# A change to a kernel

A Trainium2 kernel in raw Bass. Each change is traced through the code before it is run; then its result is given, and at the end why.

## The inputs

From the reference program:

~~~python
kernel_name = 'mk_macaron_d1_jaxref_r8_7ffc76'
~~~

The reference program's inputs, by name, type and shape:

~~~text
L0_attn_up_x: float32 [4, 1024, 128]
L0_attn_W_up: float32 [128, 256]
L0_attn_b_up: float32 [256]
L0_attn_conv_w: float32 [128, 3]
L0_attn_conv_b: float32 [128]
L0_attn_W_delta: float32 [128, 128]
L0_attn_b_delta: float32 [128]
L0_attn_W_B: float32 [128, 64]
L0_attn_b_B: float32 [64]
L0_attn_W_C: float32 [128, 64]
L0_attn_b_C: float32 [64]
L0_attn_A_log: float32 [128, 64]
L0_attn_D_skip: float32 [128]
L0_attn_W_down: float32 [128, 128]
L0_attn_b_down: float32 [128]
L0_ffn_gate_w: float32 [64, 128]
L0_ffn_gate_bias: float32 [64]
L0_ffn_Wg: float32 [64, 88, 128]
L0_ffn_Wu: float32 [64, 88, 128]
L0_ffn_Wd: float32 [64, 128, 88]
L0_ffn_Sg: float32 [176, 128]
L0_ffn_Su: float32 [176, 128]
L0_ffn_Sd: float32 [128, 176]
~~~

## The kernel

This version passes the check below. Parts that the changes do not touch are left out, as marked.

~~~python
from contextlib import ExitStack
import concourse.bass as bass
from concourse import mybir
F32 = mybir.dt.float32
F16 = mybir.dt.float16
ALU = mybir.AluOpType
ACT = mybir.ActivationFunctionType
AX_X = mybir.AxisListType.X
ds = bass.ds
P = 128
BATCH, SEQ = 4, 1024
TOKENS = BATCH * SEQ
BLK = 512
NBLK = TOKENS // BLK
HALVES = SEQ // BLK
SUB = BLK // P
HSLOTS = 4
HLAG = 3
# ... lines 19 to 27 stand in the diff
PER_GROUP = EXPERTS // GROUPS
ROUTED_ROWS = EXPERTS * INNER
ROWS = ROUTED_ROWS + SHARED
ROUTED_TILES = ROUTED_ROWS // P
TILES = -(-ROWS // P)
LAST = ROWS - (TILES - 1) * P
ROUTED_SCALE = 2.5
EPS = 1e-5
WS = 64.0
PAD = 1e30
GONE = -1e30
GPAD = GROUPS + KEEP_GROUPS
# ... lines 40 to 46 stand in the diff
            return ctx.enter_context(nc.sbuf_tensor(name, shape, dt))
        def sem(name):
            return ctx.enter_context(nc.semaphore(name))
        x = sb("x", [P, TOKENS])
# ... lines 51 to 57 stand in the diff
        F4 = sb("F4", [P, TOKENS])
        xh = F1[:, :].bitcast(F16)
        rwt = F2[:, :].bitcast(F16)
        delta = F1
        left, dx = F2, F2
        normed, conv_x = F3, F3
        gate = F4
        bs = sb("b_halves", [P, TOKENS], F16)
        cs = sb("c_halves", [P, TOKENS], F16)
        arena = sb("arena", [P, (4 + SLOTS) * SEQ])
        silu_g = [arena[:, k * BLK:(k + 1) * BLK] for k in range(2)]
        prod = [arena[:, (2 + k) * BLK:(3 + k) * BLK] for k in range(2)]
        hid = [arena[:, (4 + k) * BLK:(5 + k) * BLK] for k in range(2)]
        halves = arena[:, 6 * BLK:(6 + HSLOTS + TILES - ROUTED_TILES) * BLK].bitcast(F16)
# ... lines 72 to 92 stand in the diff
        cent, sq, xn = [cf[:, k * BLK:(k + 1) * BLK] for k in range(3)]
        sqs = [cf[:, k * BLK:(k + 1) * BLK] for k in range(2)]
        expo, score, choice, rest = [bf[:, k * NE:(k + 1) * NE] for k in range(4)]
# ... lines 96 to 111 stand in the diff
        s_aneg = sem("a_neg_ready")
        s_out = sem("out_stored")
        s_mean, s_cent, s_sq, s_var, s_rstd, s_rstd_ps, s_xn = map(sem, (
            "mean_ready", "centred", "squared", "var_ready", "rstd_ready", "rstd_spread", "normed"))
        m_mean, m_cent, m_sq, m_var, m_newton, m_rstd, m_rstd_ps, m_norm = map(sem, (
            "m_mean_ready", "m_centred", "m_squared", "m_var_ready", "m_newton_chain", "m_rstd_ready",
            "m_rstd_spread", "m_normed"))
        s_xhi, s_xlo = sem("x_high"), sem("x_low")
        s_logit, s_expo, s_rwp, s_rwt_ps, s_rwt = map(sem, (
            "logits_ready", "exp_ready", "routing_ready", "routing_transposed", "routing_stored"))
        s_vec = sem("vector_chain")
        s_g, s_u, s_rw, s_silu, s_prod, s_hid, s_hhi, s_hlo, s_dn, s_xadd = map(sem, (
            "gate_rows", "up_rows", "weight_rows", "silu_ready", "product_ready", "hidden_ready",
            "hidden_high", "hidden_low", "down_done", "x_updated"))
        s_l, s_r, s_lsb, s_gate, s_conv, s_x1, s_zd, s_zb, s_zc, s_abs, s_e, s_sp, s_rel, s_dl, s_dxs, \
            s_bh, s_ch, s_bl = map(sem, (
                "left_rows", "right_rows", "left_stored", "gate_stored", "conv_ready", "conv_x_ready",
                "delta_rows", "b_rows", "c_rows", "abs_ready", "exp_abs_ready", "log1p_ready", "relu_ready",
# ... lines 130 to 135 stand in the diff
        s_mix, s_xmix = sem("mixer_rows"), sem("x_mixed")
# ... lines 137 to 143 stand in the diff
        chunks = []
        for w, src, n in ((wg, wg_in, ROWS // 3), (wu, wu_in, ROWS // 3), (wd, wd_in, (TILES - 1) * P // 3)):
            for c in range(3):
                chunks.append((w, c * n, n, src[:, c * n:(c + 1) * n], P))
        chunks.append((wd, (TILES - 1) * P, P, wd_last, LAST))
        stage_of = [(F3, 0), (F3, 2048), (F4, 0), (F4, 2048)]
        def stage(c):
            buf, at = stage_of[c % 4]
# ... lines 152 to 175 stand in the diff
        def _(pe):
            for s in (s_dn, s_yacc, m_var):
                pe.sem_inc(s, CREDIT[s])
            def mm(dst, lhsT, rhs, start=True, stop=True):
                return pe.matmul(dst, lhsT, rhs, start=start, stop=stop)
            def column_of_rstd(t):
# ... lines 182 to 192 stand in the diff
                    for t in range(SUB):
                        i = mm(bank[:, 7, t * P:(t + 1) * P], column_of_rstd(t), eye[:, :])
                    i.then_inc(s_rstd_ps, 1)
                if place == AT_LOGITS:
                    pe.wait_ge(s_xn, r + 1)
                    for t in range(SUB):
                        i = mm(bank[:, 7, t * EXPERTS:(t + 1) * EXPERTS], xn[:, t * P:(t + 1) * P], gate_w_sb[:, :])
                    i.then_inc(s_logit, 1)
                if place == PREP:
# ... lines 202 to 214 stand in the diff
                    wh, wl = w[0][:, ds(j * P, P)], w[1][:, ds(j * P, P)]
                    mm(dst, wh, hi, True, False)
                    mm(dst, wh, lo, False, False)
                    return mm(dst, wl, hi, False, True)
                pe.wait_ge(s_silu, u + 1)
# ... lines 220 to 222 left out
            def down(j, u, slot, start=False, stop=False):
                pe.wait_ge(s_hlo, done(s_hlo, u))
                wh, wl = wd[0][:, ds(j * P, P)], wd[1][:, ds(j * P, P)]
                mm(bank[:, 6, :], wh, hid_hi[slot], start, False)
                mm(bank[:, 6, :], wh, hid_lo[slot], False, False)
# ... lines 228 to 233 stand in the diff
                base = layer * NBLK * TILES
                def tiles(blk, last=False):
                    u = base + blk * TILES
                    def step(q, j, k, start=False):
                        rows(blk, q + j, u + q + j, j % 2)
                        d = q + j - HLAG
                        if start:
                            pe.wait_ge(s_xadd, layer * NBLK + blk + 1)
# ... lines 242 to 254 left out
                    for k in range(HLAG):
                        if not last:
                            if k == 0:
                                weight_rows(blk + 1, layer * NBLK + blk + 1)
                                pe.wait_ge(s_xlo, done(s_xlo, layer * NBLK + blk + 1))
# ... lines 260 to 264 left out
                pe.wait_ge(s_xlo, done(s_xlo, layer * NBLK))
                for k in range(HLAG):
                    rows(0, k, base + k, k % 2)
                with pe.Fori(0, NBLK - 1) as blk:
                    tiles(blk)
                tiles(NBLK - 1, last=True)
            def mixer():
# ... lines 272 to 286 stand in the diff
                for n in range(NBLK):
                    pe.wait_ge(m_norm, n + 1)
                    for t in range(SUB):
                        i = mm(bank[:, 4 + n % 2, t * P:(t + 1) * P], column_of_rstd(n * SUB + t), eye[:, :])
                    i.then_inc(m_rstd_ps, 1)
                pe.wait_ge(m_norm, done(m_norm, NBLK - 1))
                with pe.Fori(0, BATCH) as b:
                    for h in range(HALVES):
                        n = b * HALVES + h
                        src = normed[:, ds(b * SEQ + h * BLK, BLK)]
                        pe.wait_ge(s_lsb, n + 1)
                        mm(bank[:, h, :], w_up_sb[:, 0:P], src).then_inc(s_l, 1)
                        pe.wait_ge(s_gate, n + 1)
                        mm(bank[:, 2 + h, :], w_up_sb[:, P:2 * P], src).then_inc(s_r, 1)
                pe.wait_ge(s_lsb, done(s_lsb, NBLK - 1))
                pe.wait_ge(s_gate, done(s_gate, NBLK - 1))
                with pe.Fori(0, BATCH) as b:
                    for h in range(HALVES):
                        n = b * HALVES + h
# ... lines 306 to 358 stand in the diff
                        pe.wait_ge(s_xmix, b * HALVES + h + 1)
                        mm(bank[:, h, :], w_down_sb[:, :], gate[:, ds(b * SEQ + h * BLK, BLK)]).then_inc(s_mix, 1)
            pe.wait_ge(s_x, 64)
            pe.wait_ge(s_small, SMALL)
            pe.wait_ge(s_const, NCONST)
            ffn(0)
            pe.wait_ge(s_xadd, NBLK + 1)
            mixer()
            pe.wait_ge(s_xmix, 2 + NBLK)
            ffn(1)
        @block.scalar
        def _(act):
            for s in (s_silu, s_lsb, s_gate, s_rel, s_crow, s_x1):
                act.sem_inc(s, CREDIT[s])
            def prepare(place, blk, r):
                if place == AT_SQUARE:
                    act.wait_ge(s_cent, r + 1)
                    act.activation(sq, cent, ACT.Square).then_inc(s_sq, 1)
                if place == AT_TANH:
                    act.wait_ge(s_xn, r + 1)
                    act.activation(xh[:, ds(blk * BLK, BLK)], xn, ACT.Copy).then_inc(s_xhi, 1)
                    act.wait_ge(s_logit, r + 1)
                    act.activation(expo, bank[:, 7, 0:NE], ACT.Tanh, scale=0.5).then_inc(s_expo, 1)
# ... lines 382 to 385 left out
            def silu(u, k):
                act.wait_ge(s_g, u + 1)
                act.wait_ge(s_prod, u + 1)
                act.activation(silu_g[k], bank[:, k, :], ACT.Silu, scale=1.0 / WS).then_inc(s_silu, 1)
            def high(u, k, slot):
                act.wait_ge(s_hid, done(s_hid, u))
                act.wait_ge(s_dn, u + 1)
                act.activation(hid_hi[slot], hid[k], ACT.Copy).then_inc(s_hhi, 1)
            def ffn(layer):
# ... lines 395 to 397 left out
                if layer == 0:
                    for c, (w, at, n, src, rows) in enumerate(chunks):
                        act.wait_ge(s_stage[c % 4], 16 * (c // 4 + 1))
                        act.activation(w[0][0:rows, at:at + n], stage(c), ACT.Copy, scale=WS).then_inc(s_whi, 1)
                base = layer * NBLK * TILES
# ... lines 403 to 423 left out
            def mixer():
                with act.Fori(0, NBLK // 2) as n:
                    for k in range(2):
                        act.wait_ge(m_cent, done(m_cent, 2 * n + k))
                        act.wait_ge(m_var, 2 * n + k + 1)
                        act.activation(sqs[k], normed[:, ds((2 * n + k) * BLK, BLK)], ACT.Square).then_inc(m_sq, 1)
                act.wait_ge(s_pad, 1)
                with act.Fori(0, BATCH) as b:
                    for h in range(HALVES):
                        n = b * HALVES + h
                        act.wait_ge(s_l, n + 1)
                        act.activation(left[:, ds(b * (SEQ + TAPS - 1) + TAPS - 1 + h * BLK, BLK)], bank[:, h, :],
                                       ACT.Identity, bias=vecs[:, V_UPL:V_UPL + 1]).then_inc(s_lsb, 1)
                    for h in range(HALVES):
                        n = b * HALVES + h
                        act.wait_ge(s_r, n + 1)
# ... lines 440 to 446 stand in the diff
                with act.Fori(0, BATCH) as b:
                    for h in range(HALVES):
                        n = b * HALVES + h
                        bias = vecs[:, V_DELTA:V_DELTA + 1]
                        at = b * SEQ + h * BLK
                        act.wait_ge(s_zd, n + 1)
                        act.wait_ge(s_dl, n + 1)
                        act.activation(decay[0][:, 0:BLK], bank[:, h, :], ACT.Abs, bias=bias).then_inc(s_abs, 1)
                        act.wait_ge(s_abs, n + 1)
                        act.activation(decay[0][:, 0:BLK], decay[0][:, 0:BLK], ACT.Exp, scale=-1.0).then_inc(s_e, 1)
                        act.wait_ge(s_e, n + 1)
                        act.activation(decay[0][:, 0:BLK], decay[0][:, 0:BLK], ACT.Ln, bias=1.0).then_inc(s_sp, 1)
                        act.activation(decay[1][:, 0:BLK], bank[:, h, :], ACT.Relu, bias=bias).then_inc(s_rel, 1)
                        act.wait_ge(s_zb, n + 1)
                        act.activation(bs[:, ds(at, BLK)], bank[:, 2 + h, :], ACT.Identity,
                                       bias=vecs[:, V_B:V_B + 1]).then_inc(s_bh, 1)
                        act.wait_ge(s_zc, n + 1)
                        act.activation(cs[:, ds(at, BLK)], bank[:, 4 + h, :], ACT.Identity,
# ... lines 465 to 483 stand in the diff
            mixer()
            ffn(1)
        @block.vector
        def _(dve):
            for s in (s_vec, m_cent, m_norm, s_prod, s_hid, s_xadd, s_bl, s_dl, s_scan, s_skip, s_xmix):
# ... lines 489 to 502 left out
            def prepare(place, blk, r):
                if place == AT_CENT:
                    dve.wait_ge(s_mean, r + 1)
                    dve.tensor_tensor(cent, x[:, ds(blk * BLK, BLK)], bank[:, 7, :], ALU.subtract).then_inc(s_cent, 1)
                if place == AT_NORM:
                    dve.wait_ge(s_rstd_ps, r + 1)
                    dve.wait_ge(s_xlo, r + 1)
                    dve.tensor_tensor(xn, cent, bank[:, 7, :], ALU.mult).then_inc(s_xn, 1)
                for first, count, at, places in ((0, NEWTON_STEPS, AT_NEWTON, AT_SPREAD - AT_NEWTON),
                                                 (NEWTON_STEPS, ROUTE_STEPS, AT_ROUTE, PREP - AT_ROUTE)):
                    if at <= place < at + places:
                        lo = first + count * (place - at) // places
                        hi = first + count * (place - at + 1) // places
                        chain(r, lo, hi)
            def chain(r, lo, hi):
# ... lines 518 to 529 left out
                def tt(o, a, b, op):
                    chained(lambda: dve.tensor_tensor(o, a, b, op))
# ... lines 532 to 542 left out
                cg = choice.rearrange("p (g e) -> p g e", g=NG)
# ... lines 544 to 549 left out
                for w in (2, 1):
                    tt(n2[:, :, 0:w], h4[:, :, 0:w], h4[:, :, w:2 * w], ALU.min)
                    tt(m2[:, :, 0:w], l4[:, :, 0:w], l4[:, :, w:2 * w], ALU.max)
                    tt(h4[:, :, 0:w], h4[:, :, 0:w], h4[:, :, w:2 * w], ALU.max)
                    tt(l4[:, :, 0:w], n2[:, :, 0:w], m2[:, :, 0:w], ALU.max)
                tt(gscore[:, :, 0:GROUPS], h4[:, :, 0].rearrange("p (t g) -> p t g", t=SUB),
# ... lines 556 to 564 stand in the diff
                tt(rest, rest, choice, ALU.not_equal)
                tt(score, score, rest, ALU.mult)
                chained(lambda: dve.tensor_reduce(denom[:, :], s3, AX_X, ALU.add))
                chained(lambda: dve.tensor_scalar(denom[:, :], denom[:, :], 1e-20, 1.0 / (ROUTED_SCALE * WS),
                                                  ALU.add, ALU.mult))
# ... lines 570 to 574 left out
                for last, ready in ((NEWTON_STEPS, s_rstd), (CHAIN, s_rwp)):
                    if lo < last <= hi:
                        dve.wait_ge(s_vec, r * CHAIN + last + 1)
                        dve.sem_inc(ready, 1)
            def hidden(u, k, block=None, routed=True):
                dve.wait_ge(s_silu, done(s_silu, u))
# ... lines 581 to 583 left out
                dve.wait_ge(s_prod, done(s_prod, u))
                dve.wait_ge(s_hlo, u + 1)
                if block is not None:
                    dve.wait_ge(s_rw, block + 1)
                if routed:
                    dve.tensor_tensor(hid[k], prod[k], bank[:, 4, :], ALU.mult).then_inc(s_hid, 1)
                else:
                    dve.tensor_scalar(hid[k], prod[k], WS, None, ALU.mult).then_inc(s_hid, 1)
            def ffn(layer):
                for place in range(PREP + 1):
                    prepare(place, 0, layer * NBLK)
                if layer == 0:
                    for c, (w, at, n, src, rows) in enumerate(chunks):
                        dve.wait_ge(s_whi, c + 1)
                        dve.scalar_tensor_tensor(w[1][0:rows, at:at + n], stage(c), WS, w[0][0:rows, at:at + n],
                                                 ALU.mult, ALU.subtract).then_inc(s_split, 1)
                base = layer * NBLK * TILES
                def tiles(blk, last=False):
# ... lines 602 to 614 left out
                    dve.wait_ge(s_dn, done(s_dn, u + TILES - 1))
                    xb = x[:, ds(blk * BLK, BLK)]
                    dve.scalar_tensor_tensor(xb, bank[:, 6, :], 0.5 / (WS * WS), xb, ALU.mult, ALU.add)\
                        .then_inc(s_xadd, 1)
# ... lines 619 to 623 left out
            def mixer():
                lp = left[:, :].rearrange("p (b t) -> p b t", b=BATCH)
                dve.memset(lp[:, :, 0:TAPS - 1], 0.0).then_inc(s_pad, 1)
                with dve.Fori(0, NBLK // 2) as n:
                    for k in range(2):
                        at = ds((2 * n + k) * BLK, BLK)
                        dve.wait_ge(m_mean, 2 * n + k + 1)
                        dve.tensor_tensor(normed[:, at], x[:, at], bank[:, k, :], ALU.subtract).then_inc(m_cent, 1)
# ... lines 632 to 636 left out
                dve.wait_ge(m_var, done(m_var, NBLK - 1))
                newton(chained, bank[:, 2, 0:NBLK * SUB], NBLK * SUB)
                dve.sem_inc(m_rstd, 1)
                for n in range(NBLK):
                    at = slice(n * BLK, (n + 1) * BLK)
                    dve.wait_ge(m_rstd_ps, n + 1)
                    dve.tensor_tensor(normed[:, at], normed[:, at], bank[:, 4 + n % 2, :], ALU.mult).then_inc(m_norm, 1)
                dve.wait_ge(s_pad, 1)
                with dve.Fori(0, BATCH) as b:
# ... lines 646 to 657 stand in the diff
                    for h in range(HALVES):
                        n = b * HALVES + h
                        at = b * SEQ + h * BLK
                        dve.wait_ge(s_rel, done(s_rel, n))
                        dve.tensor_tensor(delta[:, ds(at, BLK)], decay[0][:, 0:BLK], decay[1][:, 0:BLK], ALU.add)\
                            .then_inc(s_dl, 1)
                        dve.wait_ge(s_dl, done(s_dl, n))
                        dve.tensor_tensor(dx[:, ds(at, BLK)], delta[:, ds(at, BLK)], conv_x[:, ds(at, BLK)], ALU.mult)\
                            .then_inc(s_dxs, 1)
                        low = slice(STATE, P)
                        for dst, hi_done, bk, v in ((bs, s_bh, 2, V_B), (cs, s_ch, 4, V_C)):
                            part = dst[low, ds(at, BLK)]
# ... lines 670 to 711 stand in the diff
                        dve.wait_ge(s_mix, n + 1)
                        dve.scalar_tensor_tensor(xb, bank[:, h, :], vecs[:, V_DOWN:V_DOWN + 1], xb, ALU.add, ALU.add)\
                            .then_inc(s_xmix, 1)
            dve.wait_ge(s_x, 64)
            dve.wait_ge(s_small, SMALL)
            dve.wait_ge(s_const, NCONST)
            ffn(0)
            mixer()
            ffn(1)
        @block.gpsimd
        def _(pool):
            pool.sem_inc(s_xlo, CREDIT[s_xlo])
            pool.sem_inc(s_hlo, CREDIT[s_hlo])
            pool.sem_inc(s_term, CREDIT[s_term])
            pool.memset(mean_w[:, :], 1.0 / P).then_inc(s_const, 1)
            pool.memset(gscore[:, :, GROUPS:], PAD).then_inc(s_const, 1)
# ... lines 728 to 731 left out
            def ffn(layer):
# ... lines 733 to 736 left out
                base = layer * NBLK * TILES
# ... lines 738 to 751 left out
                    for j in range(ROUTED_TILES, TILES):
                        low(u + j, j % 2, HSLOTS + j - ROUTED_TILES)
                prepare(0, layer * NBLK)
                with pool.Fori(0, NBLK - 1) as blk:
# ... lines 756 to 767 stand in the diff
    import numpy as np
    import concourse.bacc as bacc
    from concourse.bass_utils import run_bass_kernel_spmd as run
    a = {k.split("_", 2)[2]: np.asarray(v) for k, v in inputs.items()}
    pairs = INNER // 2
    rows = lambda w: w.reshape(EXPERTS, pairs, 2, P).transpose(1, 0, 2, 3).reshape(-1, P)
    h = P
    col = lambda v: v.reshape(P, 1)
    twice = lambda v: np.concatenate([v, v], axis=-1)
# ... lines 777 to 783 stand in the diff
        "w_delta": a["W_delta"],
        "w_b2": twice(a["W_B"]),
        "w_c2": twice(a["W_C"]),
        "w_down": a["W_down"],
# ... lines 788 to 794 stand in the diff
        "wu_in": np.concatenate([rows(a["Wu"]), a["Su"]], axis=0).T,
# ... lines 796 to 802 stand in the diff
    arrays = {k: np.ascontiguousarray(v) for k, v in arrays.items()}
    nc = bacc.Bacc("TRN2", target_bir_lowering=False, num_devices=1)
    args = [nc.dram_tensor(k, v.shape, mybir.dt.from_np(v.dtype), kind="ExternalInput").ap()
            for k, v in arrays.items()]
# ... lines 807 to 810 left out
~~~

## The check

Each version is built for the chip and then run in the instruction-level simulator with its race detector on. The run must end, and the outputs must be finite and agree with the reference within bounds. A version can fail by a data race, a semaphore race, a deadlock, NaN or inf, wrong values, a read of memory that it has not written, or a refusal by the build. The simulator fills memory that was never written with NaN and refuses most reads of bytes that still belong to an earlier tile.

## Change 1, to the kernel above

~~~diff
--- before.py
+++ after.py
@@ -19,9 +19,12 @@
 PREP = 20
 MAGIC = 0x5F3759DF
 NEWTON = 3
+STATE = 64
+CH = P // 2
+PAIRS = STATE // 2
+SCANS = 2 * PAIRS
 SLOTS = 4
 YLAG = 3
-STATE = 64
 TAPS = 3
 EXPERTS, INNER, SHARED = 64, 88, 176
 GROUPS, KEEP_GROUPS, TOPK = 8, 4, 8
@@ -40,7 +43,7 @@
 V_UPL, V_UPR, V_TAP, V_CONV, V_DELTA, V_B, V_C, V_SKIP, V_DOWN = 0, 1, 2, 5, 6, 7, 8, 9, 10
 NVEC = 11
 def macaron(nc, x_in, w_up, w_delta, w_b2, w_c2, w_down, vecs_in, a_log, gate_wt, gate_bias,
-            wg_in, wu_in, wd_in, wd_last, row_of_expert_in, one_hot_in, eye_in, eye16_in, out):
+            wg_in, wu_in, wd_in, wd_last, row_of_expert_in, states_in, fold_in, eye_in, eye16_in, out):
     ctx = ExitStack()
     with ctx:
         def sb(name, shape, dt=F32):
@@ -51,7 +54,7 @@
         wg = [sb(f"wg_{k}", [P, TILES * P], F16) for k in ("high", "low")]
         wu = [sb(f"wu_{k}", [P, TILES * P], F16) for k in ("high", "low")]
         wd = [sb(f"wd_{k}", [P, TILES * P], F16) for k in ("high", "low")]
-        row_of_expert = sb("row_of_expert", [P, P], F16)
+        upper = [[x[:, (2 * k + i) * SEQ:(2 * k + i + 1) * SEQ] for i in range(2)] for k in range(2)]
         F1 = sb("F1", [P, TOKENS])
         F2 = sb("F2", [P, BATCH * (SEQ + TAPS - 1)])
         F3 = sb("F3", [P, TOKENS])
@@ -72,21 +75,19 @@
         hid_hi = [halves[:, 2 * k * BLK:(2 * k + 1) * BLK] for k in range(HSLOTS + TILES - ROUTED_TILES)]
         hid_lo = [halves[:, (2 * k + 1) * BLK:(2 * k + 2) * BLK] for k in range(HSLOTS + TILES - ROUTED_TILES)]
         decay = [arena[:, k * SEQ:(k + 1) * SEQ] for k in range(2)]
-        state = [arena[:, (2 + k) * SEQ:(3 + k) * SEQ] for k in range(2)]
-        term = [arena[:, (4 + k) * SEQ:(5 + k) * SEQ] for k in range(SLOTS)]
-        w_up_sb = sb("w_up_sb", [P, 2 * P])
-        w_delta_sb = sb("w_delta_sb", [P, P])
-        w_b_sb = sb("w_b_sb", [P, P])
-        w_c_sb = sb("w_c_sb", [P, P])
+        c_row = [arena[:, (2 + k) * SEQ:(3 + k) * SEQ] for k in range(2)]
+        state = [arena[:, (4 + k) * SEQ:(5 + k) * SEQ] for k in range(SLOTS)]
+        w_up_sb, w_delta_sb, w_b_sb, w_c_sb = [state[-1][:, lo * P:hi * P] for lo, hi in ((0, 2), (2, 3), (3, 4), (4, 5))]
         w_down_sb = sb("w_down_sb", [P, P])
         vecs = sb("vecs", [P, NVEC])
         a_neg = sb("a_neg", [P, STATE])
         gate_w_sb = sb("gate_w_sb", [P, EXPERTS])
         gate_b_sb = sb("gate_b_sb", [P, EXPERTS])
-        one_hot = sb("one_hot", [P, STATE], F16)
+        states_sb = sb("states_sb", [P, STATE * CH], F16)
+        fold = sb("fold", [P, 3 * CH])
         eye = sb("eye", [P, P])
-        eye16 = sb("eye16", [P, P], F16)
-        mean_w = sb("mean_w", [P, P])
+        eye16, row_of_expert = [state[2][:, k * P // 2:(k + 1) * P // 2].bitcast(F16) for k in range(2)]
+        mean_w = sb("mean_w", [P, 1])
         NE = SUB * EXPERTS
         NG = SUB * GROUPS
         cf, bf = cs[:, :].bitcast(F32), bs[:, :].bitcast(F32)
@@ -96,16 +97,18 @@
         hi4, lo4 = [bf[:, (4 * NE + k * NG * 4):(4 * NE + (k + 1) * NG * 4)] for k in range(2)]
         mn, ml = [bf[:, (5 * NE + k * NG * 2):(5 * NE + (k + 1) * NG * 2)] for k in range(2)]
         rwp = bs[:, 12 * NE:14 * NE].rearrange("p (t e) -> p t e", t=SUB)
-        top8 = sb("top8", [P, 2, SUB, 8])
+        top8, gleft, gmask = [bf[:, 7 * NE + a:7 * NE + b] for a, b in ((0, 16 * SUB), (16 * SUB, 28 * SUB), (28 * SUB, 36 * SUB))]
+        top8 = top8.rearrange("p (k t e) -> p k t e", k=2, t=SUB)
+        gleft = gleft.rearrange("p (t g) -> p t g", t=SUB)
         gscore = sb("gscore", [P, SUB, GPAD])
-        gleft = sb("gleft", [P, SUB, GPAD])
-        gmask = sb("gmask", [P, NG])
         denom = sb("denom", [P, SUB])
         nt = NBLK * SUB
-        var_t, tmp_t, rstd_t = [sb(f"rstd_{k}", [P, nt]) for k in range(3)]
+        var_t, tmp_t, rstd_t = [bf[:, 7 * NE + 36 * SUB + k * nt:7 * NE + 36 * SUB + (k + 1) * nt] for k in range(3)]
         bank = ctx.enter_context(nc.psum_tensor("bank", [P, 8, BLK], F32))
         s_x = sem("x_loaded")
         s_small = sem("small_loaded")
+        s_states = sem("states_loaded")
+        s_again = sem("tables_loaded_again")
         s_stage = [sem(f"stage_loaded{k}") for k in range(4)]
         s_split = sem("weights_split")
         s_const = sem("constants_set")
@@ -130,6 +133,7 @@
                 "delta_ready", "dx_ready", "b_high", "c_high", "bc_low"))
         s_taps = sem("conv_chain")
         s_pad = sem("left_padded")
+        s_rep, s_back = [sem(f"replicated{k}") for k in range(2)], sem("x_back")
         s_bps, s_cps, s_dec, s_crow, s_dbx, s_scan, s_term, s_yacc, s_skip, s_gated = map(sem, (
             "b_spread", "c_spread", "decay_ready", "c_copied", "dbx_ready", "scan_done", "term_ready",
             "term_added", "y_skip", "gated_ready"))
@@ -137,7 +141,7 @@
         s_pass = sem("passed")
         s_whi = sem("weight_highs_made")
         CREDIT = {s_cent: 1, s_silu: 2, s_prod: 2, s_hid: 2, s_hlo: 2, s_dn: HSLOTS, s_xadd: 1, s_xlo: 1,
-                  s_lsb: 2, s_gate: 2, s_rel: 2, s_bl: 4, s_dl: 1, s_scan: 2, s_crow: 1, s_term: 2,
+                  s_lsb: 2, s_gate: 2, s_rel: 2, s_bl: 4, s_dl: 1, s_scan: 2, s_crow: 1, s_term: 4,
                   s_yacc: SLOTS, s_skip: 1, s_xmix: 2, s_x1: 1, s_vec: 1, m_cent: 2, m_var: 2, m_norm: 2}
         def done(s, i):
             return CREDIT[s] + i + 1
@@ -152,24 +156,51 @@
             return buf[0:chunks[c][4], at:at + chunks[c][2]]
         AT_MEAN, AT_CENT, AT_SQUARE, AT_VAR, AT_NEWTON, AT_SPREAD, AT_NORM, AT_LOGITS, AT_TANH, AT_ROUTE = \
             0, 1, 1, 2, 3, 6, 7, 8, 8, 9
+        REP = 16 * 6
         block = ctx.enter_context(nc.Block())
         @block.sync
         def _(sp):
             for k in range(4):
                 w = TOKENS // 4
                 sp.dma_start(x[:, k * w:(k + 1) * w], x_in[:, k * w:(k + 1) * w]).then_inc(s_x, 16)
-            for dst, src in ((gate_w_sb, gate_wt), (gate_b_sb, gate_bias), (eye16, eye16_in), (vecs, vecs_in),
-                             (a_neg, a_log), (w_up_sb, w_up), (w_delta_sb, w_delta), (w_b_sb, w_b2),
-                             (w_c_sb, w_c2), (w_down_sb, w_down), (one_hot, one_hot_in), (eye, eye_in), (row_of_expert, row_of_expert_in)):
-                sp.dma_start(dst[:, :], src).then_inc(s_small, 16)
+            for dst, src in ((gate_w_sb[:, :], gate_wt), (gate_b_sb[:, :], gate_bias), (eye16, eye16_in),
+                             (eye[:, :], eye_in), (row_of_expert, row_of_expert_in), (vecs[:, :], vecs_in),
+                             (a_neg[:, :], a_log), (fold[:, :], fold_in), (w_down_sb[:, :], w_down),
+                             (w_up_sb, w_up), (w_delta_sb, w_delta), (w_b_sb, w_b2), (w_c_sb, w_c2)):
+                sp.dma_start(dst, src).then_inc(s_small, 16)
             for c, (w, at, n, src, rows) in enumerate(chunks):
                 if c >= 4:
                     sp.wait_ge(s_split, c - 4 + 1)
                 sp.dma_start(stage(c), src).then_inc(s_stage[c % 4], 16)
-            with sp.Fori(0, NBLK) as blk:
-                sp.wait_ge(s_xadd, done(s_xadd, NBLK + blk))
-                sp.dma_start(out[:, ds(blk * BLK, BLK)], x[:, ds(blk * BLK, BLK)]).then_inc(s_out, 16)
+            sp.dma_start(states_sb[:, :], states_in).then_inc(s_states, 16)
+            def store(layer):
+                with sp.Fori(0, NBLK) as blk:
+                    sp.wait_ge(s_xadd, done(s_xadd, layer * NBLK + blk))
+                    sp.dma_start(out[:, ds(blk * BLK, BLK)], x[:, ds(blk * BLK, BLK)]).then_inc(s_out, 16)
+            store(0)
             sp.wait_ge(s_out, 16 * NBLK)
+            up, lo, hi = slice(CH, P), slice(0, CH), slice(CH, P)
+            for b in range(BATCH):
+                at = slice(b * SEQ, (b + 1) * SEQ)
+                sp.wait_ge(s_dxs, HALVES * (b + 1))
+                if b >= 2:
+                    sp.wait_ge(s_scan, done(s_scan, (b - 1) * SCANS - 1))
+                for src, dst in zip((delta, dx), upper[b % 2]):
+                    sp.dma_start(dst[lo, :], src[up, at]).then_inc(s_rep[b % 2], 16)
+                    sp.dma_start(dst[hi, :], src[up, at]).then_inc(s_rep[b % 2], 16)
+                sp.wait_ge(s_rep[b % 2], REP * (b // 2) + 16 * 4)
+                for src in (delta, dx):
+                    sp.dma_start(src[hi, at], src[0:CH, at]).then_inc(s_rep[b % 2], 16)
+            for k in range(2):
+                if k == 1:
+                    sp.wait_ge(s_yacc, done(s_yacc, BATCH * SCANS - 2))
+                    for dst, src in ((eye16, eye16_in), (row_of_expert, row_of_expert_in)):
+                        sp.dma_start(dst, src).then_inc(s_again, 16)
+                sp.wait_ge(s_scan, done(s_scan, (BATCH - 1 + k) * SCANS - 1))
+                part = slice(k * TOKENS // 2, (k + 1) * TOKENS // 2)
+                sp.dma_start(x[:, part], out[:, part]).then_inc(s_back, 16)
+            store(1)
+            sp.wait_ge(s_out, 2 * 16 * NBLK)
         SMALL = 16 * 13
         NCONST = 8
         @block.tensor
@@ -182,11 +213,11 @@
                 return rstd_t[:, t:t + 1].broadcast_to([P, P])
             def prepare(place, blk, r):
                 if place == AT_MEAN:
-                    mm(bank[:, 7, :], mean_w[:, :], x[:, ds(blk * BLK, BLK)]).then_inc(s_mean, 1)
+                    mm(bank[:, 7, :], mean_w[:, :].broadcast_to([P, P]), x[:, ds(blk * BLK, BLK)]).then_inc(s_mean, 1)
                 if place == AT_VAR:
                     pe.wait_ge(s_sq, r + 1)
                     for t in range(SUB):
-                        i = mm(bank[:, 7, t:t + 1], sq[:, t * P:(t + 1) * P], mean_w[:, 0:1])
+                        i = mm(bank[:, 7, t:t + 1], sq[:, t * P:(t + 1) * P], mean_w[:, :])
                     i.then_inc(s_var, 1)
                 if place == AT_SPREAD:
                     pe.wait_ge(s_rstd, r + 1)
@@ -202,13 +233,13 @@
                     pe.wait_ge(s_rwp, r + 1)
                     dst = bank[:, 7, 0:BLK // 2].bitcast(F16)
                     for t in range(SUB):
-                        i = pe.transpose(dst[:, t * P:(t + 1) * P], rwp[:, t, :], eye16[:, :])
+                        i = pe.transpose(dst[:, t * P:(t + 1) * P], rwp[:, t, :], eye16)
                     i.then_inc(s_rwt_ps, 1)
             def weight_rows(blk, n):
                 pe.wait_ge(s_rwt, n + 1)
                 if not (isinstance(n, int) and n == 0):
                     pe.wait_ge(s_hid, done(s_hid, n * TILES - (TILES - ROUTED_TILES) - 1))
-                mm(bank[:, 4, :], row_of_expert[:, :], rwt[:, ds(blk * BLK, BLK)]).then_inc(s_rw, 1)
+                mm(bank[:, 4, :], row_of_expert, rwt[:, ds(blk * BLK, BLK)]).then_inc(s_rw, 1)
             def rows(blk, j, u, k):
                 hi, lo = xh[:, ds(blk * BLK, BLK)], xh[:, ds(blk * BLK + TOKENS, BLK)]
                 def product(dst, w):
@@ -228,6 +259,8 @@
                 mm(bank[:, 6, :], wl, hid_hi[slot], False, stop).then_inc(s_dn, 1)
             def ffn(layer):
                 for place in range(PREP + 1):
+                    if layer == 1 and place == PREP:
+                        pe.wait_ge(s_again, 16 * 2)
                     prepare(place, 0, layer * NBLK)
                 if layer == 0:
                     pe.wait_ge(s_split, len(chunks))
@@ -272,15 +305,15 @@
                 def variance(n, k):
                     pe.wait_ge(m_sq, n + 1)
                     for t in range(SUB):
-                        i = mm(bank[:, 2, ds(n * SUB + t, 1)], sqs[k][:, t * P:(t + 1) * P], mean_w[:, 0:1])
+                        i = mm(bank[:, 2, ds(n * SUB + t, 1)], sqs[k][:, t * P:(t + 1) * P], mean_w[:, :])
                     i.then_inc(m_var, 1)
                 for k in range(2):
-                    mm(bank[:, k, :], mean_w[:, :], x[:, k * BLK:(k + 1) * BLK]).then_inc(m_mean, 1)
+                    mm(bank[:, k, :], mean_w[:, :].broadcast_to([P, P]), x[:, k * BLK:(k + 1) * BLK]).then_inc(m_mean, 1)
                 with pe.Fori(0, NBLK // 2 - 1) as n:
                     for k in range(2):
                         variance(2 * n + k, k)
                         pe.wait_ge(m_cent, 2 * n + k + 3)
-                        mm(bank[:, k, :], mean_w[:, :], x[:, ds((2 * n + k + 2) * BLK, BLK)]).then_inc(m_mean, 1)
+                        mm(bank[:, k, :], mean_w[:, :].broadcast_to([P, P]), x[:, ds((2 * n + k + 2) * BLK, BLK)]).then_inc(m_mean, 1)
                 for k in range(2):
                     variance(NBLK - 2 + k, k)
                 pe.wait_ge(m_rstd, 1)
@@ -306,53 +339,53 @@
                         src = conv_x[:, ds(b * SEQ + h * BLK, BLK)]
                         pe.wait_ge(s_x1, done(s_x1, b))
                         pe.wait_ge(s_rel, n + 1)
-                        mm(bank[:, h, :], w_delta_sb[:, :], src).then_inc(s_zd, 1)
+                        mm(bank[:, h, :], w_delta_sb, src).then_inc(s_zd, 1)
                         pe.wait_ge(s_bl, 2 * n + 1)
-                        mm(bank[:, 2 + h, :], w_b_sb[:, :], src).then_inc(s_zb, 1)
+                        mm(bank[:, 2 + h, :], w_b_sb, src).then_inc(s_zb, 1)
                         pe.wait_ge(s_bl, 2 * n + 2)
-                        mm(bank[:, 4 + h, :], w_c_sb[:, :], src).then_inc(s_zc, 1)
+                        mm(bank[:, 4 + h, :], w_c_sb, src).then_inc(s_zc, 1)
                 pe.wait_ge(s_bl, done(s_bl, 2 * NBLK - 1))
                 pe.wait_ge(s_rel, done(s_rel, NBLK - 1))
-                def pair(b, n, adds):
-                    halves = [(h, *add) for add in adds for h in range(HALVES)]
-                    def add_half():
-                        if not halves:
-                            return
-                        h, base, j, start, stop = halves.pop(0)
-                        if h == 0:
-                            if start:
-                                pe.wait_ge(s_skip, b + 1)
-                            pe.wait_ge(s_term, done(s_term, base + j))
-                        i = mm(bank[:, 6 + h, :], eye[:, :], term[j % SLOTS][:, h * BLK:(h + 1) * BLK], start, stop)
+                def add(u, k, b=None, stop=False):
+                    if b is not None:
+                        pe.wait_ge(s_skip, b + 1)
+                    pe.wait_ge(s_term, done(s_term, u))
+                    to_y = fold[:, CH:] if k % 2 == 0 else fold[:, 0:P]
+                    for h in range(HALVES):
+                        i = mm(bank[:, 6 + h, :], to_y, state[k][:, h * BLK:(h + 1) * BLK], b is not None, stop)
                         if h == HALVES - 1:
                             i.then_inc(s_yacc, 1)
-                    if n is None:
-                        while halves:
-                            add_half()
-                        return
-                    for stack, first, freed, ready in ((bs, 0, s_scan, s_bps), (cs, 4, s_crow, s_cps)):
+                        yield
+                def spread(b, p, stack, first, ready):
+                    sel = states_sb[:, ds(2 * CH * p, 2 * CH)]
+                    for h in range(HALVES):
+                        i = mm(bank[:, first + h, :], sel, stack[:, ds(b * SEQ + h * BLK, BLK)])
+                    i.then_inc(ready, 1)
+                def pair(b, p, k, adds):
+                    n = b * PAIRS + p
+                    halves = [step for one in adds for step in (one,) * HALVES]
+                    pe.wait_ge(s_scan, 2 * n + 1)
+                    spread(b, p, bs, 2 * k, s_bps)
+                    for one in halves[:2]:
+                        next(one)
+                    pe.wait_ge(s_crow, n + 1)
+                    spread(b, p, cs, 4, s_cps)
+                    for one in halves[2:]:
+                        next(one)
+                pe.wait_ge(s_states, 16)
+                for b in range(BATCH):
+                    u = b * SCANS
+                    over = [] if b == 0 else [add(u - YLAG + k, (SLOTS - YLAG + k) % SLOTS, stop=(k == YLAG - 1))
+                                              for k in range(YLAG)]
+                    pair(b, 0, 0, over[:2])
+                    pair(b, 1, 1, over[2:] + [add(u, 0, b)])
+                    with pe.Fori(1, PAIRS // 2) as q:
                         for k in range(2):
-                            at = n[0] + n[1] + k
-                            sel = one_hot[:, ds(at, 1)].broadcast_to([P, P])
-                            pe.wait_ge(freed, b * STATE + at + 1)
-                            for h in range(HALVES):
-                                to = first + h + (2 * k if stack is bs else 0)
-                                i = mm(bank[:, to, :], sel, stack[:, ds(b * SEQ + h * BLK, BLK)])
-                            i.then_inc(ready, 1)
-                            for _ in range({(0, 0): 1, (0, 1): 0, (4, 0): 2, (4, 1): 1}[first, k]):
-                                add_half()
-                def states(b, first=False):
-                    u = b * STATE
-                    over = [] if first else [(u - STATE, STATE - YLAG + k, False, k == YLAG - 1) for k in range(YLAG)]
-                    pair(b, (0, 0), over[:2])
-                    pair(b, (0, 2), over[2:] + [(u, 0, True, False)])
-                    with pe.Fori(1, STATE // SLOTS) as q:
-                        for k in range(0, SLOTS, 2):
-                            pair(b, (SLOTS * q, k), [(u + SLOTS * q, k - YLAG + j, False, False) for j in range(2)])
-                states(0, first=True)
-                with pe.Fori(1, BATCH) as b:
-                    states(b)
-                pair(BATCH, None, [((BATCH - 1) * STATE, STATE - YLAG + k, False, k == YLAG - 1) for k in range(YLAG)])
+                            pair(b, 2 * q + k, k, [add(u + SLOTS * q + 2 * k - YLAG + j, (2 * k - YLAG + j) % SLOTS)
+                                                   for j in range(2)])
+                for k in range(YLAG):
+                    for _ in add(BATCH * SCANS - YLAG + k, (SLOTS - YLAG + k) % SLOTS, stop=(k == YLAG - 1)):
+                        pass
                 with pe.Fori(0, BATCH) as b:
                     for h in range(HALVES):
                         pe.wait_ge(s_gated, b + 1)
@@ -440,7 +473,7 @@
                         act.activation(gate[:, ds(b * SEQ + h * BLK, BLK)], bank[:, 2 + h, :], ACT.Silu,
                                        bias=vecs[:, V_UPR:V_UPR + 1]).then_inc(s_gate, 1)
                     act.wait_ge(s_conv, b + 1)
-                    act.activation(conv_x[:, ds(b * SEQ, SEQ)], state[0], ACT.Silu,
+                    act.activation(conv_x[:, ds(b * SEQ, SEQ)], state[2], ACT.Silu,
                                    bias=vecs[:, V_CONV:V_CONV + 1]).then_inc(s_x1, 1)
                 act.preload_act_table_set("natural_log_exp_and_others")
                 act.activation(a_neg[:, :], a_neg[:, :], ACT.Exp).then_inc(s_aneg, 1)
@@ -465,19 +498,20 @@
                                        bias=vecs[:, V_C:V_C + 1]).then_inc(s_ch, 1)
                 act.wait_ge(s_aneg, 2)
                 act.wait_ge(s_dl, 1 + NBLK)
-                with act.Fori(0, BATCH) as b:
-                    with act.Fori(0, STATE // SLOTS) as q:
-                        for k0 in range(0, SLOTS, 2):
-                            for k in (k0, k0 + 1):
-                                act.wait_ge(s_scan, b * STATE + SLOTS * q + k + 1)
-                                act.activation(decay[k % 2], delta[:, ds(b * SEQ, SEQ)], ACT.Exp,
-                                               scale=a_neg[:, ds(SLOTS * q + k, 1)]).then_inc(s_dec, 1)
-                            for k in (k0, k0 + 1):
-                                u = b * STATE + SLOTS * q + k
-                                act.wait_ge(s_cps, u + 1)
-                                act.wait_ge(s_yacc, u + 1)
-                                act.activation(term[k].rearrange("p (h t) -> p h t", h=HALVES), bank[:, 4:6, :],
-                                               ACT.Copy).then_inc(s_crow, 1)
+                for b in range(BATCH):
+                    parts = (delta[:, b * SEQ:(b + 1) * SEQ], upper[b % 2][0])
+                    act.wait_ge(s_rep[b % 2], REP * (b // 2 + 1))
+                    with act.Fori(0, PAIRS // 2) as q:
+                        for k in range(2):
+                            n = b * PAIRS + 2 * q + k
+                            for c in range(2):
+                                act.wait_ge(s_scan, 2 * n + c + 1)
+                                act.activation(decay[c], parts[c], ACT.Exp,
+                                               scale=a_neg[:, ds(c * PAIRS + 2 * q + k, 1)]).then_inc(s_dec, 1)
+                            act.wait_ge(s_cps, n + 1)
+                            act.wait_ge(s_term, 2 * n + 2)
+                            act.activation(c_row[k].rearrange("p (h t) -> p h t", h=HALVES), bank[:, 4:6, :],
+                                           ACT.Copy).then_inc(s_crow, 1)
             act.wait_ge(s_small, SMALL)
             act.wait_ge(s_const, NCONST)
             ffn(0)
@@ -556,9 +590,9 @@
                    l4[:, :, 0].rearrange("p (t g) -> p t g", t=SUB), ALU.add)
                 each(lambda t: dve.max(top8[:, 0, t, :], gscore[:, t, :]))
                 each(lambda t: dve.match_replace(gleft[:, t, :], top8[:, 0, t, :], gscore[:, t, :], GONE))
-                tt(gmask[:, :].rearrange("p (t g) -> p t g", t=SUB), gscore[:, :, 0:GROUPS],
+                tt(gmask.rearrange("p (t g) -> p t g", t=SUB), gscore[:, :, 0:GROUPS],
                    gleft[:, :, 0:GROUPS], ALU.not_equal)
-                tt(cg, cg, gmask[:, :].unsqueeze(2).broadcast_to([P, NG, PER_GROUP]), ALU.mult)
+                tt(cg, cg, gmask.unsqueeze(2).broadcast_to([P, NG, PER_GROUP]), ALU.mult)
                 at = [slice(t * EXPERTS, (t + 1) * EXPERTS) for t in range(SUB)]
                 each(lambda t: dve.max(top8[:, 1, t, :], choice[:, at[t]]))
                 each(lambda t: dve.match_replace(rest[:, at[t]], top8[:, 1, t, :], choice[:, at[t]], GONE))
@@ -646,12 +680,12 @@
                     tap = [left[:, ds(b * (SEQ + TAPS - 1) + k, SEQ)] for k in range(TAPS)]
                     w = [vecs[:, V_TAP + k:V_TAP + k + 1] for k in range(TAPS)]
                     dve.wait_ge(s_lsb, done(s_lsb, b * HALVES + HALVES - 1))
-                    dve.tensor_scalar(term[0], tap[0], w[0], None, ALU.mult).then_inc(s_taps, 1)
+                    dve.tensor_scalar(state[0], tap[0], w[0], None, ALU.mult).then_inc(s_taps, 1)
                     dve.wait_ge(s_taps, 2 * b + 1)
-                    dve.scalar_tensor_tensor(term[1], tap[1], w[1], term[0], ALU.mult, ALU.add).then_inc(s_taps, 1)
+                    dve.scalar_tensor_tensor(state[1], tap[1], w[1], state[0], ALU.mult, ALU.add).then_inc(s_taps, 1)
                     dve.wait_ge(s_taps, 2 * b + 2)
                     dve.wait_ge(s_x1, b + 1)
-                    dve.scalar_tensor_tensor(state[0], tap[2], w[2], term[1], ALU.mult, ALU.add).then_inc(s_conv, 1)
+                    dve.scalar_tensor_tensor(state[2], tap[2], w[2], state[1], ALU.mult, ALU.add).then_inc(s_conv, 1)
                 dve.wait_ge(s_aneg, 1)
                 dve.tensor_scalar(a_neg[:, :], a_neg[:, :], -1.0, None, ALU.mult).then_inc(s_aneg, 1)
                 with dve.Fori(0, BATCH) as b:
@@ -670,42 +704,45 @@
                             dve.wait_ge(hi_done, n + 1)
                             dve.scalar_tensor_tensor(part, bank[low, bk + h, :], vecs[low, v:v + 1], part,
                                                      ALU.add, ALU.subtract).then_inc(s_bl, 1)
-                dve.wait_ge(s_dxs, NBLK)
                 def split(ap):
                     return ap.rearrange("p (h t) -> p h t", h=HALVES)
-                def pair(b, n):
-                    for k in range(2):
-                        dbx = bank[:, 2 * k:2 * k + 2, :]
-                        dve.wait_ge(s_bps, b * STATE + n + k + 1)
-                        dve.tensor_tensor(dbx, dbx, split(dx[:, ds(b * SEQ, SEQ)]), ALU.mult).then_inc(s_dbx, 1)
-                    for k in range(2):
-                        u = b * STATE + n + k
+                def pair(b, p, k):
+                    n = b * PAIRS + p
+                    parts = (dx[:, b * SEQ:(b + 1) * SEQ], upper[b % 2][1])
+                    pairs_b = bank[:, 2 * k:2 * k + 2, :]
+                    dbx = (bank[:, 2 - 2 * k:4 - 2 * k, :], pairs_b)
+                    dve.wait_ge(s_bps, n + 1)
+                    dve.wait_ge(s_scan, 2 * n + 2)
+                    for c in range(2):
+                        dve.tensor_tensor(dbx[c], pairs_b, split(parts[c]), ALU.mult).then_inc(s_dbx, 1)
+                    for c in range(2):
+                        u = 2 * n + c
                         dve.wait_ge(s_dbx, u + 1)
                         dve.wait_ge(s_dec, u + 1)
-                        dve.wait_ge(s_term, u + 1)
-                        dve.tensor_tensor_scan(state[k], decay[k],
-                                               bank[:, 2 * k:2 * k + 2, :].rearrange("p h t -> p (h t)"),
+                        dve.wait_ge(s_yacc, u + 1)
+                        dve.tensor_tensor_scan(state[2 * k + c], decay[c], dbx[c].rearrange("p h t -> p (h t)"),
                                                0.0, ALU.mult, ALU.add).then_inc(s_scan, 1)
                 def finish(b):
                     at = b * SEQ
-                    dve.wait_ge(s_yacc, done(s_yacc, b * STATE + STATE - 1))
+                    dve.wait_ge(s_yacc, done(s_yacc, b * SCANS + SCANS - 1))
                     dve.scalar_tensor_tensor(split(delta[:, ds(at, SEQ)]), split(conv_x[:, ds(at, SEQ)]),
                                              vecs[:, V_SKIP:V_SKIP + 1], bank[:, 6:8, :], ALU.mult, ALU.add)\
                         .then_inc(s_skip, 1)
                     dve.wait_ge(s_skip, done(s_skip, b))
                     dve.tensor_tensor(gate[:, ds(at, SEQ)], gate[:, ds(at, SEQ)], delta[:, ds(at, SEQ)], ALU.mult)\
                         .then_inc(s_gated, 1)
-                def states(b, first=False):
-                    pair(b, 0)
-                    if not first:
+                for b in range(BATCH):
+                    dve.wait_ge(s_rep[b % 2], REP * (b // 2 + 1))
+                    for k in range(2):
+                        pair(b, k, k)
+                    if b > 0:
                         finish(b - 1)
-                    with dve.Fori(1, STATE // 2) as p:
-                        pair(b, 2 * p)
-                states(0, first=True)
-                with dve.Fori(1, BATCH) as b:
-                    states(b)
+                    with dve.Fori(1, PAIRS // 2) as q:
+                        for k in range(2):
+                            pair(b, 2 * q + k, k)
                 finish(BATCH - 1)
                 with dve.Fori(0, BATCH) as b:
+                    dve.wait_ge(s_back, 8 * b + 16)
                     for h in range(HALVES):
                         n = b * HALVES + h
                         xb = x[:, ds(b * SEQ + h * BLK, BLK)]
@@ -756,12 +793,12 @@
                     tiles(blk)
                 tiles(NBLK - 1, last=True)
             ffn(0)
-            with pool.Fori(0, BATCH * STATE // SLOTS) as q:
+            with pool.Fori(0, BATCH * SCANS // SLOTS) as q:
                 for k in range(SLOTS):
                     u = SLOTS * q + k
+                    pool.wait_ge(s_crow, done(s_crow, 2 * q + k // 2))
                     pool.wait_ge(s_scan, done(s_scan, u))
-                    pool.wait_ge(s_crow, done(s_crow, u))
-                    pool.tensor_tensor(term[k], state[k % 2], term[k], ALU.mult).then_inc(s_term, 1)
+                    pool.tensor_tensor(state[k], state[k], c_row[k // 2], ALU.mult).then_inc(s_term, 1)
             ffn(1)
 _OUT = (P, TOKENS)
 def kernel(**inputs):
@@ -777,7 +814,7 @@
     wd_rows = np.concatenate([rows(a["Wd"].transpose(0, 2, 1)), a["Sd"].T], axis=0)
     full = (TILES - 1) * P
     row_of_expert = np.repeat(np.eye(EXPERTS, dtype=np.float16), 2, axis=1)
-    one_hot = np.eye(STATE, dtype=np.float16)
+    states = np.repeat(np.eye(STATE, dtype=np.float16), CH, axis=1)
     arrays = {
         "x_in": a["up_x"].reshape(TOKENS, P).T,
         "w_up": a["W_up"],
@@ -788,7 +825,7 @@
         "vecs_in": np.concatenate([col(a["b_up"][:P]), col(a["b_up"][P:]), a["conv_w"], col(a["conv_b"]),
                                    col(a["b_delta"]), col(twice(a["b_B"])), col(twice(a["b_C"])),
                                    col(a["D_skip"]), col(a["b_down"])], axis=1),
-        "a_log": a["A_log"],
+        "a_log": a["A_log"].reshape(2, CH, PAIRS, 2).transpose(3, 1, 0, 2).reshape(P, STATE),
         "gate_wt": a["gate_w"].T,
         "gate_bias": np.broadcast_to(a["gate_bias"], (P, EXPERTS)),
         "wg_in": np.concatenate([rows(a["Wg"]), a["Sg"]], axis=0).T,
@@ -796,7 +833,9 @@
         "wd_in": wd_rows[:full].reshape(TILES - 1, P, h).transpose(1, 0, 2).reshape(P, full),
         "wd_last": wd_rows[full:],
         "row_of_expert_in": np.concatenate([row_of_expert, row_of_expert], axis=0),
-        "one_hot_in": np.concatenate([one_hot, one_hot], axis=0),
+        "states_in": np.concatenate([states, states], axis=0),
+        "fold_in": np.concatenate([np.zeros((P, CH)), np.tile(np.eye(CH), (2, 1)), np.zeros((P, CH))],
+                                  axis=1).astype(np.float32),
         "eye_in": np.eye(P, dtype=np.float32),
         "eye16_in": np.eye(P, dtype=np.float16),
     }
~~~

### Trace

1. Hunks in order.
- Constants: CH=64, PAIRS=32, SCANS=64. The argument list takes `states_in, fold_in`.
- `upper` is four SEQ-wide views over `x`. `c_row` and four `state` slots divide the arena. `w_up_sb`..`w_c_sb` become views of `state[3]`; `eye16` and `row_of_expert` become views of `state[2]`. `mean_w` shrinks to [P,1]; routing and rstd scratch move into `bf`.
- New semaphores are `s_states`, `s_again`, `s_rep[2]` and `s_back`. The `s_term` credit becomes 4.
- sync: `store(0)`, replication into `upper`, reload of tables and of `x`, `store(1)`.
- PE: broadcast `mean_w`, selector matmuls over `states_sb`, `fold` adds into banks 6-7.
- ACT: two decays per pair, and the C copy into `c_row`.
- DVE: conv through `state[0..2]`, paired products and scans, the final update gated by `s_back`.
- pool: in-place `state[k]` times `c_row`. Host: matching tables.

2. Does it still fit? Bytes per partition:
- x 16384, weights 6*11776=70656, F1+F3+F4 49152, F2 16416, bs+cs 16384, arena 32768: 201760.
- states_sb 8192, fold 768, w_down 512, eye 512, a_neg, gate_w and gate_b 768, gscore 192, vecs 44, denom 16, mean_w 4: 11008.
- The total is 212768 against about 208 KiB. The margin is small, and rounding the three odd sizes to 32 adds 64. It likely fits.

3. Do the `bf` views overrun? 7*NE=1792, plus 36*SUB=144 gives 1936, plus 3*32 gives 2032, under 2048. `rwp` ends at f16 column 14*NE, which is `bf` column 1792, so there is no overlap. `rstd_t` is last read by the PE before `m_rstd_ps`; `bs` is overwritten by ACT only after the conv path, which follows `m_norm`.

4. Are the tables inside `state[2]` and `state[3]` intact during ffn(0)? `halves` ends at (6+4+2)*BLK = 6*SEQ; `state[2]` starts at 6*SEQ. They are. Conv writes `state[2]` after DVE's last `s_xadd`, which follows the PE's readers. `state[3]` is first scanned at u=3, after all delta, B and C matmuls.
The reload waits `s_yacc, done(s_yacc, BATCH * SCANS - 2)`, covering u=254, the last user of slot 2. The PE waits `s_again` 32 before the layer-1 transpose. This place is closed.

5. Is replication ordered? For b=0 sync waits `s_dxs` 2, sends four DMAs, waits `s_rep[0]` 64, then sends two more, reaching 96=REP. For b=2 the wait is 96+64=160, with `s_scan` at 2+64, so batch 0's scans are done. ACT and DVE wait 96, then 192. Each threshold equals every increment issued so far, so partial DMA counts cannot satisfy it.
`x` is overwritten only after `s_out` 128, so `out` holds the ffn(0) result.

6. Scan loop, pair n with k=n%2. The PE spreads B into banks 2k,2k+1 after `s_scan >= 2n+1`: scans through 2n-2 are done. Pair n-1 put `dbx[0]` in exactly those banks, and scan 2n-2 read it. DVE waits 2n+2 before overwriting the other pair, so scan 2n-1 is done.
For n=5: the PE needs 11 (nine scans, u=0..8), and DVE needs 12 (ten). These bank hand-offs are closed.
- decay[c]: 2n+c+1 with credit 2 leaves scan 2n-2+c finished, its last reader.
- c_row: `s_term >= 2n+2` with credit 4 means 2n-2 terms, through pair n-2.
- state[k]: `s_yacc >= u+1` with credit 4 frees u-4.
- cs spread: `s_crow >= n+1` with credit 1 means n copies.

7. Can the batch turn deadlock? At b=1 the PE finishes `over` (u=61..63) in pairs 0 and 1, then `add(u,0,1)` waits `s_skip` 2. DVE does pairs 0 and 1 and then `finish(0)`, which waits `s_yacc` 4+64. Pair 1's B spread and the last old add precede the skip wait, so it resolves. At b=0, `add(0,0,0)` needs only the skip credit and term 0. Last trip: PE adds u=253..255 after the loop, reaching `s_yacc` 260, which `finish(3)` awaits.

8. Values: even k uses `fold[:, CH:]`, identity in output columns 0..63; odd k uses `fold[:, 0:P]`, identity in 64..127. Each sums the two state halves into the right channel half. `a_log` is permuted to match, with partition half choosing 2p or 2p+1. Nothing wrong appears here.

9. Reload of `x`. sync issues two DMAs:
`sp.dma_start(x[:, part], out[:, part]).then_inc(s_back, 16)` for k=0,1.
Half 0 waits scans through 191 (last use of `upper[0]`); half 1 waits scan 255. The bytes are free at both points. The total ever added to `s_back` is 2*16=32. The name is new in this change, so no unchanged hidden line can increment it; it has no credit entry.

10. The consumer: `with dve.Fori(0, BATCH) as b:` then `dve.wait_ge(s_back, 8 * b + 16)`. By hand: b=0 waits 16, b=1 waits 24, b=2 waits 32, b=3 waits 40. Could 40 be met? Only 32 is ever posted, and `Fori(0, BATCH)` runs four trips, as the PE's loop over the same batches does. DVE stops at b=3.
The PE then waits for `s_xmix` 2+NBLK=10, but b=0..2 give only 2+6=8. ffn(1) never starts on the PE, `s_xadd` stays short, and sync waits in `store(1)`. No engine can raise `s_back` further. It is a hang.

11. Is something else met earlier? The two reloads share `s_back` with no wait on it between them. The Trainium skill's DMA page warns that two DMAs in flight on one semaphore can satisfy a count before the first has landed. The wait of 16 at b=0 might be seen as a semaphore race, and 24 is a mid-DMA count. In practice half 0 is issued a whole batch of scans before half 1, so 16 is normally complete long before. This is a possible earlier report, not a certain one.

12. Weighing: space, bank hand-offs, batch turns and tables all close. The wait for 40 against a total of 32 fails on every schedule, so the version is expected to hang in the mixer's last update loop. The shared-semaphore ambiguity is the main rival.

Verdict before the run: it deadlocks (chance of passing: 3 in 100).

### Result

The version failed with a semaphore race.

~~~text
SemaphoreRace: DVE (I-7095) waits for semaphore $167 x_back >= 16, which can be met by SP (I-139) (incremented it to 16) and also by SP (I-144) (incremented it to 32): on hardware the wait may pass after either.
~~~

## Trying a fix

Step 11 found this race: DVE's `x_back >= 16` at b=0 can be met by SP I-139 or I-144. Step 10's unreachable 40 sits on the same line. The repair must wait once for both reloads, 32, before any trip updates `x`.

~~~diff
--- before.py
+++ after.py
@@ -742,6 +742,6 @@
                             pair(b, 2 * q + k, k)
                 finish(BATCH - 1)
+                dve.wait_ge(s_back, 2 * 16)
                 with dve.Fori(0, BATCH) as b:
-                    dve.wait_ge(s_back, 8 * b + 16)
                     for h in range(HALVES):
                         n = b * HALVES + h
~~~

The count 32 is the sum of both reloads, so neither alone can satisfy it, and no later increment exists. SP needs only scan 255 and `s_yacc` 259 to issue them; DVE's `finish(3)` already needs 260, so no cycle arises. The wait also orders reads of `out` before `store(1)`. Space is unchanged. The remaining risk is a second fault in the large rewrite, such as another race or wrong value, hidden by the first. Chance of passing: 85 in 100.

The patched version passed the check.

The run confirms that one wait for 32, the sum of both reloads, satisfies the race check and lets the kernel end with right values; the patched version was not run on a chip. The patch cures the fault and keeps both reloads on one semaphore. It gives up an overlap: batches 0 and 1 need only the first half of `x`, yet now also wait for the second reload. No other printed place needs mending.

## Why change 1 failed

For a wait for at least a count, an increment that the wait does not count is safe when it is ordered after the wait, or after the increments that the wait counts. The second reload had neither order: sync waits on `s_yacc` and `s_scan` between the two, never on `s_back`.

The Trainium skill's DMA page gives the reason: a DMA's engines finish independently, so two DMAs in flight on one semaphore can fill a count before the earlier has landed. A chip could thus read stale `x` columns. That is unlikely here, since the first reload is released a batch of scans earlier, but it is unordered.

Before the change `x` stayed in place through the mixer, so this update had no reload to wait for.

The trace in hindsight. Step 12 went wrong in ranking; step 11 had the real cause. Step 11 called it "a possible earlier report, not a certain one" because "16 is normally complete long before". That is elapsed time, not an order, and the missing wait was visible in the printed lines without timing anything.

Position also decided it. The ambiguous wait is the b=0 trip, while the hang of step 10 needs b=3, three trips later in the same DVE loop. Step 12 put the later fault first.

The arithmetic of step 10 stands: 16, 24, 32, 40 against a total of 32. The result does not show that hang, because the checker stopped earlier. The patched version lacks it, since it waits once, for 32.

To carry over. When a change lets two DMAs raise one semaphore, check that the second is ordered after the consumer's wait for the first or after the first's completion, or that the consumer waits only for their full total; a long gap in time between them is no order. When the same wait also carries a loop index, compare its last value with the total posted, and rank the faults by which trip meets each.
